# A change to a kernel

A Trainium2 kernel in Tile. Each change is traced through the code before it is run; then its result is given, and at the end why.

## The inputs

From the reference program:

~~~python
kernel_name = 'mk_conv_attn_hybrid_d2_conv_nhwc256_8cb289'
~~~

The reference program's inputs, by name, type and shape:

~~~text
x: float32 [8, 32, 32, 256]
L0_conv_conv_w: float32 [3, 3, 256, 192]
L0_conv_conv_b: float32 [192]
L0_conv_qkv_w: float32 [256, 192]
L0_conv_qkv_b: float32 [192]
L0_conv_attn_w: float32 [64, 64]
L0_conv_attn_b: float32 [64]
L0_conv_key_rel_w: float32 [63, 8]
L0_conv_key_rel_h: float32 [63, 8]
L1_attn_W_q: float32 [256, 128]
L1_attn_W_k: float32 [256, 128]
L1_attn_W_v: float32 [256, 128]
L1_attn_W_o: float32 [128, 256]
L1_attn_b_o: float32 [256]
L1_ffn_Wr: float32 [256, 8]
L1_ffn_br: float32 [8]
L1_ffn_W1: float32 [8, 256, 512]
L1_ffn_b1: float32 [8, 512]
L1_ffn_W2: float32 [8, 512, 256]
L1_ffn_b2: float32 [8, 256]
L1_ffn_gamma: float32 [256]
L1_ffn_beta: float32 [256]
~~~

## The kernel

This version passes the check below. Parts that the changes do not touch are left out, as marked.

~~~python
import math
from contextlib import ExitStack
from itertools import chain
import concourse.bass as bass
import concourse.tile as tile
from concourse import mybir
from concourse._compat import with_exitstack
from concourse.masks import make_identity
FP = mybir.dt.float32
I32 = mybir.dt.int32
AF = mybir.ActivationFunctionType
ALU = mybir.AluOpType
AX = mybir.AxisListType
PSUM = bass.MemoryType.PSUM
P = 128
B, HH, WW, C = 8, 32, 32, 256
S = HH * WW
NT = S // P
KC = C // P
NH, DH, DK = 8, 8, 64
HG = 4
NG = NH // HG
CO = C - DK
U = 128
E, F = 8, 512
NF = F // P
TOPK = 2
IB = 256
NIB = IB // P
GSIZE = 8
# ... lines 31 to 57 left out
):
# ... lines 59 to 61 left out
    const = ctx.enter_context(tc.tile_pool(name="const", bufs=1))
    keep = ctx.enter_context(tc.tile_pool(name="keep", bufs=1))
    mv2 = keep.tile([P, B, NT, 2], FP, tag="mv2", name="mv2")
    meanT = keep.tile([P, KC, B], FP, tag="meanT", name="meanT")
    dram = ctx.enter_context(tc.tile_pool(name="dram", bufs=1, space=bass.MemoryType.DRAM))
    Td = [dram.tile([P, NT, C], FP, tag=f"Td{b}", name=f"Td{b}") for b in range(B)]
    ident = const.tile([P, P], FP, tag="ident", name="ident")
    make_identity(nc, ident)
    ones = const.tile([P, P], FP, tag="ones", name="ones")
    nc.gpsimd.memset(ones, 1.0)
    def layer_stats(st, mv, n, eps):
        for i in range(n):
            nc.vector.bn_aggr(mv[:, i, :], st[:, i : i + 1, :])
        rs = mv[:, 0:n, 1:2]
        nc.vector.tensor_scalar(rs, rs, eps, None, ALU.add)
        nc.scalar.activation(rs, rs, AF.Sqrt)
        nc.vector.reciprocal(rs, rs)
    with ExitStack() as ph:
        wp = ph.enter_context(tc.tile_pool(name="wp", bufs=1))
        work = ph.enter_context(tc.tile_pool(name="work", bufs=1))
        drw = ph.enter_context(tc.tile_pool(name="drw", bufs=1, space=bass.MemoryType.DRAM))
        ps_lg = ph.enter_context(tc.tile_pool(name="ps_lg", bufs=2, space=PSUM))
        ps_st = ph.enter_context(tc.tile_pool(name="ps_st", bufs=3, space=PSUM))
        ps_po = ph.enter_context(tc.tile_pool(name="ps_po", bufs=1, space=PSUM))
        def load_image(b):
            t = work.tile([P, NT, C], FP, tag="T", name="T", bufs=2)
            eng = nc.gpsimd if b else nc.sync
            eng.dma_start(
                out=t.rearrange("p (r j) c -> p r j c", j=4), in_=xt[b].rearrange("(r p j) c -> p r j c", p=P, j=4)
            )
            return t
        T = {0: load_image(0)}
        def lg_tile(name):
            return ps_lg.tile([P, 2, 512], FP, tag="lg", name=name)
        def po_tile(name):
            return ps_po.tile([P, 512], FP, tag="po", name=name)
        def st_tile(name):
            return ps_st.tile([P, 512], FP, tag="st", name=name)
        raws = []
        for n, table in (("h", key_rel_h), ("w", key_rel_w)):
            raw = wp.tile([table.shape[0], DH], FP, tag=f"raw{n}", name=f"raw{n}")
            nc.scalar.dma_start(out=raw, in_=table)
            raws.append((n, raw))
        qkvw = wp.tile([P, KC, 3 * DK], FP, tag="qkvw", name="qkvw")
        nc.scalar.dma_start(out=qkvw, in_=qkv_w.rearrange("(k p) o -> p k o", p=P))
        kqb = wp.tile([P, 1], FP, tag="kqb", name="kqb")
        nc.sync.dma_start(out=kqb, in_=qkv_b[0 : 2 * DK].rearrange("(p o) -> p o", o=1))
        kqs = wp.tile([P, 1], FP, tag="kqs", name="kqs")
        nc.gpsimd.memset(kqs[0:DK, :], 1.0)
        nc.gpsimd.memset(kqs[DK : 2 * DK, :], DH**-0.5)
        kqbs = wp.tile([P, 1], FP, tag="kqbs", name="kqbs")
        nc.vector.tensor_tensor(kqbs, kqb, kqs, ALU.mult)
        vb = wp.tile([P, DK], FP, tag="vb", name="vb")
        nc.sync.dma_start(out=vb, in_=qkv_b[2 * DK :].partition_broadcast(P))
        l0b = wp.tile([P, 1, C], FP, tag="l0b", name="l0b")
        nc.sync.dma_start(out=l0b[:, 0, 0:CO], in_=conv_b.partition_broadcast(P))
        nc.sync.dma_start(out=l0b[:, 0, CO:C], in_=attn_b.partition_broadcast(P))
        taps = work.tile([P, 4096], FP, tag="F", name="taps", bufs=3)[:, 0 : 9 * KC * CO]
# ... lines 120 to 122 left out
        aw = wp.tile([DK, DK], FP, tag="aw", name="aw")
        nc.sync.dma_start(out=aw, in_=attn_w)
        wqkv1 = wp.tile([P, 3, KC, U], FP, tag="wqkv1", name="wqkv1")
        for i, w in enumerate((w_q, w_k, w_v)):
            nc.sync.dma_start(out=wqkv1[:, i], in_=w.rearrange("(k p) u -> p k u", p=P))
        wo = wp.tile([U, C], FP, tag="wo", name="wo")
        nc.sync.dma_start(out=wo, in_=w_o)
        bo = wp.tile([P, 1, C], FP, tag="bo", name="bo")
        nc.sync.dma_start(out=bo[:, 0, :], in_=b_o.partition_broadcast(P))
        gsel = wp.tile([P, P // GSIZE], FP, tag="gsel", name="gsel")
        nc.vector.tensor_reduce(gsel, ident.rearrange("p (g d) -> p g d", d=GSIZE), AX.X, ALU.add)
        gavg = wp.tile([P, P // GSIZE, GSIZE], FP, tag="gavg", name="gavg")
# ... lines 135 to 138 left out
        esel = wp.tile([P, 32], FP, tag="esel", name="esel")
        nc.vector.tensor_reduce(esel, ident.rearrange("p (c r) -> p r c", r=32), AX.X, ALU.add)
        hsel = wp.tile([P, HG], FP, tag="hsel", name="hsel")
        nc.vector.tensor_reduce(hsel, esel.rearrange("p (h d) -> p h d", d=DH), AX.X, ALU.add)
        mcols = []
        for i in range(2):
            mc = wp.tile([P, 4, 68], FP, tag=f"mcol{i}", name=f"mcol{i}")
            nc.gpsimd.memset(mc, 0.0)
            mcols.append(mc)
        tab = wp.tile([P, 1], FP, tag="tab", name="tab")
        vall = wp.tile([P, NT, (NH - 1) * (DH + 1) + 32], FP, tag="vall", name="vall")
        nc.gpsimd.memset(vall, 1.0)
        vown = vall[:, :, 0 : NH * (DH + 1)].rearrange("p t (h d) -> p t h d", d=DH + 1)
        NV, NQ = 6, WW // 4
        gdif = wp.tile([P, NV, KC, HH + 2, NQ], FP, tag="gdif", name="gdif")
        nc.gpsimd.memset(gdif, 0.0)
        gflat = gdif.rearrange("p v k h w -> p v k (h w)")
        def pt_tile(name):
            return work.tile([P, 2048], FP, tag="pt", name=name, bufs=4)
        def f_tile(name):
            return work.tile([P, 2, 4, 512], FP, tag="F", name=name, bufs=3)
        def tables():
            rel = []
            for n, raw in raws:
                M = raw.shape[0]
                rep = work.tile([P, 2048], FP, tag="pt", name=f"rep{n}", bufs=4)[0:M, 0:P].rearrange(
# ... lines 165 to 169 left out
                if n == "h":
                    bd = work.tile([P, 2048], FP, tag="pt", name="bdh", bufs=4)[:, 0 : M * HG]
                    bd = bd.rearrange("p (m h) -> p m h", h=HG)
                else:
                    bd = wp.tile([P, M, HG], FP, tag="bdw", name="bdw")
# ... lines 175 to 179 left out
            def half_w(rows, m, k):
                return bdw[rows, (m + 16 * k) * HG : (m + 16 * k + 16) * HG]
            NM = 48
            reld = wp.tile([P, NM, 16, HG], FP, tag="reld", name="reld")
            def reld_steps():
                nc.gpsimd.tensor_copy(reld4[:, :, 0, :], bdh[:, 0:NM, :])
                for j in range(1, 16):
                    eng = nc.vector if j % 2 else nc.gpsimd
                    eng.tensor_tensor(reld4[:, :, j, :], bdh[:, j : j + NM, :], bdh[:, 0:NM, :], ALU.subtract)
            reld4 = reld
            reld = reld.rearrange("p m j h -> p m (j h)")
            def half_h(rows, m, k):
                return reld[rows, m + 16 * k, :]
            return half_w, half_h, reld_steps
        def key_patterns():
            KM = []
            oh = wp.tile([P, 16 + DH], FP, tag="oh", name="oh")
            nc.vector.tensor_copy(oh[:, 0:1], esel[:, 0:1])
            nc.vector.tensor_tensor(oh[:, 1:16], esel[:, 1:16], esel[:, 0:1].to_broadcast([P, 15]), ALU.add)
            nc.vector.tensor_copy(oh[:, 16:24], esel[:, 24:32])
            for i in range(NG):
                km = wp.tile([P, 2, 4, P], FP, tag=f"km{i}", name=f"km{i}")
                for a in range(2):
                    kv = km[:, a].rearrange("p g (y x) -> p g y x", y=8)
                    for g in range(4):
                        nc.gpsimd.tensor_copy(kv[:, g], oh[:, 0:16].unsqueeze(1).to_broadcast([P, 8, 16]))
                        nc.gpsimd.tensor_tensor(
                            kv[:, g], kv[:, g], oh[:, 16:24].unsqueeze(2).to_broadcast([P, 8, 16]), ALU.add
                        )
                KM.append(km)
            return KM
        convw = wp.tile([P, NV, 3, KC * CO], FP, tag="convw", name="convw")
        def conv_weights(taps):
            taps = taps.rearrange("p (a b n) -> p b a n", a=3, b=3)
            w0, w1, w2 = (taps[:, i] for i in range(3))
            cw = [convw[:, v] for v in range(NV)]
            nc.scalar.mul(cw[4], w0, 0.25)
            nc.scalar.copy(cw[5], w2)
            nc.vector.tensor_tensor(cw[1], w0, w2, ALU.add)
            yield
            nc.vector.tensor_tensor(cw[0], cw[1], w1, ALU.add)
            nc.scalar.mul(cw[0], cw[0], -1.0 / 6)
            yield
            nc.vector.tensor_tensor(cw[1], cw[1], w1, ALU.subtract)
            nc.scalar.mul(cw[1], cw[1], -1.0 / 6)
            yield
            nc.vector.scalar_tensor_tensor(cw[3], w2, 4.0, w0, ALU.mult, ALU.add)
            yield
            nc.vector.scalar_tensor_tensor(cw[2], w1, 2.0, cw[3], ALU.mult, ALU.add)
            nc.scalar.mul(cw[2], cw[2], 1.0 / 24)
            yield
            nc.vector.scalar_tensor_tensor(cw[3], w1, -2.0, cw[3], ALU.mult, ALU.add)
            nc.scalar.mul(cw[3], cw[3], 1.0 / 24)
            yield
        def norm_steps(b, held):
            xT = pt_tile("xT").rearrange("p (k s) -> p k s", k=KC)
            st = work.tile([P, KC, 2, 6], FP, tag="gst", name="gst", bufs=2)
            mv = work.tile([P, KC, 2], FP, tag="gmv", name="gmv", bufs=2)
            for kc in range(KC):
                tp = lg_tile("tpx").rearrange("p q (j t) -> p (q j) t", j=4)
                for t in range(NT):
                    nc.tensor.transpose(tp[:, t, :], T[b][:, t, kc * P : (kc + 1) * P], ident)
                nc.vector.tensor_copy(xT[:, kc, :], tp.rearrange("p t k -> p (t k)"))
                for q in range(2):
                    nc.vector.bn_stats(st[:, kc, q, :], xT[:, kc, q * 512 : (q + 1) * 512])
                yield True
                nc.vector.bn_aggr(mv[:, kc, :], st[:, kc].rearrange("p q s -> p (q s)"))
            nc.gpsimd.tensor_tensor(T[b], T[b], l0b.to_broadcast([P, NT, C]), ALU.add)
            mean, var = mv[:, :, 0:1], mv[:, :, 1:2]
            pm = st_tile("pm")
            nc.tensor.matmul(pm[:, 0:KC], lhsT=gavg, rhs=mv[:, :, 0], start=True, stop=True)
            gm = work.tile([P, KC, 1], FP, tag="gm", name="gm", bufs=2)
            nc.vector.tensor_copy(gm[:, :, 0], pm[:, 0:KC])
            dm = work.tile([P, KC, 1], FP, tag="dm", name="dm", bufs=2)
            nc.vector.tensor_tensor(dm, mean, gm, ALU.subtract)
            nc.vector.tensor_tensor(dm, dm, dm, ALU.mult)
            nc.vector.tensor_tensor(dm, dm, var, ALU.add)
            yield True
            pv = st_tile("pv")
            nc.tensor.matmul(pv[:, 0:KC], lhsT=gavg, rhs=dm[:, :, 0], start=True, stop=True)
            gr = work.tile([P, KC], FP, tag="gr", name="gr", bufs=2)
            nc.vector.tensor_scalar(gr, pv[:, 0:KC], 1e-5, None, ALU.add)
            nc.scalar.activation(gr, gr, AF.Sqrt)
            nc.vector.reciprocal(gr, gr)
            xn = f_tile("x").rearrange("p a e s -> p (a e s)")[:, 0 : KC * S]
            xn = xn.rearrange("p (k a c j x) -> p k a c j x", k=KC, a=2, j=4, x=16)
            for kc in range(KC):
                for a in range(2):
                    nc.vector.tensor_scalar(
                        xn[:, kc, a],
                        xT[:, kc, a * 512 : (a + 1) * 512].rearrange("p (j x c) -> p c j x", j=4, x=16),
                        gm[:, kc, :],
                        gr[:, kc : kc + 1],
                        ALU.subtract,
                        ALU.mult,
                    )
            held["xn"] = xn
        def by_fours(xn):
            two = nc.vector.tensor_tensor
            def stt(out, one, factor, two):
                for a in range(2):
                    nc.vector.scalar_tensor_tensor(out[:, a], one[:, a], factor, two[:, a], ALU.mult, ALU.add)
            for part in range(2):
                for kc in range(KC):
                    d1, d2, d3, d4 = (xn[:, kc, :, :, j].rearrange("p a c x -> p a x c") for j in range(4))
                    v = [gdif[:, i, kc, 1 : HH + 1, :].rearrange("p (a x) c -> p a x c", a=2) for i in range(NV)]
                    if part == 0:
                        stt(v[2], d2, -4.0, d4)
                        yield
                        stt(v[3], d1, -4.0, d3)
                        yield
                        two(v[4], d4, d2, ALU.subtract)
                        two(v[5], d3, d1, ALU.subtract)
                        yield
                        two(v[0], v[2], v[3], ALU.add)
                        two(v[1], v[2], v[3], ALU.subtract)
                        yield
                        continue
                    stt(v[2], v[5], 2.0, v[4])
                    yield
                    stt(v[3], v[5], -2.0, v[4])
                    yield
                    stt(v[4], d2, -4.0, v[4])
                    yield
                    stt(v[4][:, :, :, 1:NQ], d4[:, :, :, 0 : NQ - 1], 4.0, v[4][:, :, :, 1:NQ])
                    yield
                    nc.vector.tensor_scalar(v[5], v[5], -4.0, None, ALU.mult)
                    two(v[5], v[5], d3, ALU.subtract)
                    two(v[5][:, :, :, 0 : NQ - 1], v[5][:, :, :, 0 : NQ - 1], d1[:, :, :, 1:NQ], ALU.add)
                    yield
        def input_steps(b, held):
            xn = held["xn"].rearrange("p k a c j x -> p k (a c j x)")
            kq = work.tile([P, S], FP, tag="kq", name="kq")
            pv = st_tile("pvv").rearrange("p (j c) -> p j c", c=DK)
            for q in range(2):
# ... lines 315 to 335 left out
                for j in range(4 * q, 4 * q + 4):
                    for kc in range(KC):
                        nc.tensor.matmul(
                            pv[:, j, :],
                            lhsT=xn[:, kc, j * P : (j + 1) * P],
                            rhs=qkvw[:, kc, 2 * DK : 3 * DK],
                            start=kc == 0,
                            stop=kc == KC - 1,
                        )
                    if j + 1 < NT:
                        yield 0.43, 0
            for g in range(NG):
                for a in range(2):
                    for hl in range(HG):
                        r = 32 * ((hl + 2 * a) % HG) + 16
                        h = g * HG + hl
                        nc.sync.dma_start(
                            out=KM[g][r : r + DH, a].rearrange("p e k -> p (e k)"),
                            in_=kq[h * DH : (h + 1) * DH, a * 512 : (a + 1) * 512],
                        )
            nc.vector.tensor_tensor(
                vown[:, :, :, 0:DH],
                pv.rearrange("p j (h d) -> p j h d", d=DH),
                vb.rearrange("p (h d) -> p h d", d=DH).unsqueeze(1).to_broadcast([P, NT, NH, DH]),
                ALU.add,
            )
            yield 0.43, 2
            kqv = kq.rearrange("p (x y) -> p x y", y=WW)
            rh = [work.tile([P, S], FP, tag="rh", name="rh", bufs=2) for _ in range(NG)]
            rw = f_tile("rw").rearrange("p a e s -> p (a e s)")
            rw = [rw[:, g * S : (g + 1) * S] for g in range(NG)]
            rwd = [drw.tile([P, S], FP, tag="rwd", name="rwd", bufs=2 * NG) for _ in range(NG)]
            rwq = work.tile([P, NT, NG, P], FP, tag="rwq", name="rwq")
            held.update(kq=kq, rh=rh, rwd=rwd, rwq=rwq)
            for which in range(2):
                for half in range(2):
                    prs = lg_tile("prel")
                    for i in range(16):
                        a = half * 16 + i
                        for g in range(NG):
                            rows = slice(DK + 32 * g, DK + 32 * g + 32)
                            dst = prs[:, g, i * 32 : (i + 1) * 32]
                            if which == 0:
                                table, mov, m = half_w, kqv[rows, :, a], WW - 1 - a
                            else:
                                table, mov, m = half_h, kqv[rows, a, :], HH - 1 - a
                            for k in range(2):
# ... lines 383 to 385 left out
                        if i == 7:
                            yield 1.4, 4 - which * half
                    for g in range(NG):
                        if which == 0:
                            dst = rw[g].rearrange("p (x y) -> p y x", y=WW)[:, half * 16 : half * 16 + 16, :]
                            src = prs[:, g, :].rearrange("p (y x) -> p y x", x=HH)
                        else:
                            dst, src = rh[g][:, half * 512 : (half + 1) * 512], prs[:, g, :]
                        if g == 0:
                            nc.vector.tensor_copy(dst, src)
                        else:
                            nc.scalar.copy(dst, src)
                    if which == 0 and half == 1:
                        for g in range(NG):
                            nc.sync.dma_start(out=rwd[g], in_=rw[g])
                    yield 1.4, 4 - which * half
            for t2 in range(NT // 2):
                tp = st_tile("tpw").rearrange("p (t g c) -> p t g c", t=2, g=NG)
# ... lines 404 to 407 left out
                if t2 % 2:
                    nc.vector.tensor_copy(rwq[:, t2 * 2 : t2 * 2 + 2], tp)
                else:
                    nc.scalar.copy(rwq[:, t2 * 2 : t2 * 2 + 2], tp)
                yield 0.43, 0
            held["units"] = [Unit(0, kq, rh, rwd)]
        def conv_steps(b, place):
            n = 3 * KC
            for r in range(2):
                four = T[b][:, 4 * r : 4 * r + 4, 0:CO]
                for pair in range(3):
                    pc = place[0]("pc")[:, 0 : 2 * CO].rearrange("p (v o) -> p v o", v=2)
                    for v in range(2):
                        for i in range(n):
                            dy, kc = divmod(i, KC)
                            at = (16 * r + dy) * NQ
                            nc.tensor.matmul(
                                pc[:, v, :],
                                lhsT=gflat[:, 2 * pair + v, kc, at : at + P],
                                rhs=convw[:, 2 * pair + v, dy, kc * CO : (kc + 1) * CO],
                                start=i == 0,
                                stop=i == n - 1,
                            )
                            if v and i == n - 1:
                                m = work.tile([P, 2, CO], FP, tag="m", name="m", bufs=2)
                                nc.scalar.copy(m, pc)
                                add = nc.gpsimd.tensor_tensor
                                if pair == 2:
                                    add(four[:, 0:4:3], four[:, 0:4:3], m, ALU.add)
                                else:
                                    sd = work.tile([P, 2, CO], FP, tag="sd", name="sd")
                                    add(sd[:, 0], m[:, 0], m[:, 1], ALU.add)
                                    add(sd[:, 1], m[:, 0], m[:, 1], ALU.subtract)
                                    if pair:
                                        nc.scalar.mul(sd[:, 1], sd[:, 1], 2.0)
                                    add(four[:, 0:2], four[:, 0:2], sd, ALU.add)
                                    if pair:
                                        nc.scalar.mul(m, sd, 4.0)
                                        sd = m
                                    add(four[:, 2:4], four[:, 2:4], sd, ALU.add)
                            yield
        class Unit:
            def __init__(self, n, kq, rh, rwd):
                self.g, self.half = divmod(n, 2)
                g, cols = self.g, slice(self.half * 512, self.half * 512 + 512)
                self.rh = rh[g][:, cols]
                self.F = f_tile("F")
                for a in range(2):
                    for hl in range(HG):
                        r = 32 * ((hl + 2 * a) % HG)
                        h = g * HG + hl
                        nc.sync.dma_start(
                            out=self.F[r : r + 16, a],
                            in_=rh[g][a * 64 + hl : a * 64 + 64 : HG, cols].unsqueeze(1).to_broadcast([16, 4, 512]),
                        )
                        nc.sync.dma_start(
                            out=self.F[r + 16 : r + 24, a],
                            in_=kq[DK + h * DH : DK + (h + 1) * DH, cols].unsqueeze(1).to_broadcast([DH, 4, 512]),
                        )
                for a in range(2):
                    for hl in range(HG):
                        r = 32 * ((hl + 2 * a) % HG)
                        nc.sync.dma_start(
                            out=self.F[r + 24 : r + 32, a],
                            in_=rwd[g].rearrange("(e j h) s -> h j e s", e=4, h=HG)[hl, :, :, cols],
                        )
                self.mx = work.tile([P, 4, HG], FP, tag="mx", name="mx", bufs=2)
                self.pts = {}
                self.po = None
            def score(self, n, rwq):
                i, hl = divmod(n, HG)
                if hl == 0:
                    self.my = work.tile([P, WW, HG], FP, tag="my", name="my", bufs=2)
                my = self.my
                lg = lg_tile("lg")
                for a in range(2):
                    r = 32 * ((hl + 2 * a) % HG)
                    nc.tensor.matmul(
                        lg[:, a, :],
# ... lines 487 to 491 left out
                nc.vector.tensor_reduce(
                    my[:, :, hl], lg.rearrange("p a (y x) -> p y a x", y=WW), AX.XY, ALU.max
                )
                if hl == HG - 1:
                    nc.vector.tensor_tensor(
                        my, my, rwq[:, self.half * 4 + i, self.g].rearrange("p (y h) -> p y h", h=HG), ALU.add
                    )
                    nc.vector.tensor_reduce(self.mx[:, i, :], my.rearrange("p y h -> p h y"), AX.X, ALU.max)
            def fold(self, n):
                mc = mcols[n % 2]
                for c in (0, 64):
                    nc.vector.tensor_scalar(mc[:, :, c : c + HG], self.mx, -1.0, None, ALU.mult)
                pm = st_tile("pmx")
                for i in range(4):
                    nc.tensor.transpose(pm[0:68, i * P : (i + 1) * P], mc[:, i, :], ident)
                mb = work.tile([P, 512], FP, tag="mb", name="mb")
                nc.vector.tensor_tensor(mb[0:68], pm[0:68], self.rh[0:68], ALU.add)
                F = self.F
                for a, r, c in ((0, slice(0, P, 32), slice(0, 4)), (1, slice(64, P, 32), slice(64, 66)), (1, slice(0, 64, 32), slice(66, 68))):
                    k = c.stop - c.start
                    nc.sync.dma_start(out=F[r, a], in_=mb[c].unsqueeze(1).to_broadcast([k, 4, 512]))
# ... lines 513 to 528 left out
            def gather(self, j, parts):
# ... lines 530 to 541 left out
                if parts[-1] == 3:
                    pt = self.pts.pop(j)
                    if j == NT - 1:
                        self.close()
                        if self.g == NG - 1 and self.half:
                            nc.scalar.activation(tab, pt[:, 3, 0:1], AF.Sqrt)
            def close(self):
                self.os = work.tile([P, 512], FP, tag="os", name="os")
                nc.scalar.copy(
                    self.os.rearrange("p (j t) -> p j t", j=4), self.po.rearrange("p (t j) -> p j t", j=4)
                )
            def settle(self, at):
# ... lines 554 to 557 left out
                rc = work.tile([P, 4, HG, 1], FP, tag="rc", name="rc", bufs=2)
                nc.vector.reciprocal(rc, pav[:, :, :, DH : DH + 1])
                nc.vector.tensor_tensor(
                    at[:, self.half * 4 : self.half * 4 + 4, self.g * 32 : self.g * 32 + 32].rearrange(
                        "p i (h d) -> p i h d", d=DH
                    ),
                    pav[:, :, :, 0:DH],
                    rc.to_broadcast([P, 4, HG, DH]),
                    ALU.mult,
                )
        NU = 2 * NG
        LAG = 2
        def conv_layer_attention(b, units, kq, rh, rwd, rwq, conv, early, ahead, more):
            at = work.tile([P, NT, DK], FP, tag="at", name="at")
            units.append(Unit(1, kq, rh, rwd))
            left = conv.left
            lead = NT + LAG
            first = min(left, 3 * KC)
            conv.run(first)
            left -= first
            for s in range(NU * NT + lead + 2):
                u, j = divmod(s, NT)
                w, k = divmod(s - lead, NT)
                g, l = divmod(s - lead - 1, NT)
                score, weigh, gather = u < NU, 0 <= w < NU, 0 <= g < NU
                if score:
                    units[u].score(2 * j, rwq)
                    if weigh:
                        units[w].weigh(k, (1,), st_tile)
                        units[w].weigh(k, (3,), st_tile)
                    if gather and l:
                        units[g].gather(l, (0, 1))
                    units[u].score(2 * j + 1, rwq)
                    if weigh:
                        units[w].weigh(k, (0,), st_tile)
                        units[w].weigh(k, (2,), st_tile)
                    if gather:
                        units[g].gather(l, (2, 3) if l else (0, 1, 2, 3))
                else:
                    if weigh:
                        units[w].weigh(k, (0,), st_tile)
                        units[w].weigh(k, (2,), st_tile)
                        units[w].weigh(k, (1, 3), lg_tile)
                    if gather:
                        units[g].gather(l, (0, 1, 2, 3))
                if g == NU:
                    more(KC, 0)
                if 0 <= g and g <= NU and l == 0 and g > 0:
                    units[g - 1].settle(at)
                if g == NU:
                    more(NT // 2, 0)
                if not weigh:
                    todo = -(-left // (lead - s))
                    conv.run(todo)
                    left -= todo
                if s == 5:
                    early()
                if s > NU * NT:
                    next(ahead, None)
                if s % NT == 0 and 0 < u <= NU:
                    units[u - 1].fold(u - 1)
                if s % NT == 0 and 0 < u < NU - 1:
                    units.append(Unit(u + 1, kq, rh, rwd))
            aT = pt_tile("aT")[0:DK, 0:S]
            for q in range(2):
                tp = st_tile("tpa").rearrange("p (j t) -> p j t", j=4)
                for j in range(4):
                    nc.tensor.transpose(tp[0:DK, j, :], at[:, q * 4 + j, :], ident)
                dst, src = aT[:, q * 512 : (q + 1) * 512], tp[0:DK].rearrange("p j t -> p (j t)")
                if q == 0:
                    nc.vector.tensor_copy(dst, src)
                else:
                    nc.scalar.copy(dst, src)
            more(KC, 0)
            pp = st_tile("pp").rearrange("p (t c) -> p t c", c=DK)
            for t in range(NT):
                nc.tensor.matmul(pp[:, t, :], lhsT=aT[:, t * P : (t + 1) * P], rhs=aw, start=True, stop=True)
            nc.vector.tensor_tensor(T[b][:, :, CO:C], pp, T[b][:, :, CO:C], ALU.add)
            more(0, 4)
        def attention_layer(b, fill, whole):
            st = work.tile([P, NT, 6], FP, tag="lst", name="lst")
            mv = work.tile([P, NT, 2], FP, tag="lmv", name="lmv")
# ... lines 640 to 645 left out
            for q in range(2):
                tps = [st_tile("tpn").rearrange("p (j t) -> p j t", j=4) for _ in range(KC)]
                for j in range(4):
                    t = q * 4 + j
                    n = work.tile([P, C], FP, tag="n", name="n", bufs=2)
# ... lines 651 to 695 left out
            rs = work.tile([P, NT, 1], FP, tag="rs", name="rs")
            rc = work.tile([P, NT, 1], FP, tag="rc1", name="rc1")
            pts = {}
            st2 = work.tile([P, NT, 6], FP, tag="lst", name="lst2")
            def scores(i):
# ... lines 701 to 710 left out
                nm = work.tile([P, 1], FP, tag="nm", name="nm", bufs=4)
# ... lines 712 to 727 left out
            def gather(ib):
                po = po_tile("po1")
                pt = pts.pop(ib)
                for jc in range(NT):
                    nc.tensor.matmul(
                        po[:, 0:IB], lhsT=v1[:, jc, :], rhs=pt[:, jc, :], start=jc == 0, stop=jc == NT - 1
                    )
                os = work.tile([P, 512], FP, tag="os", name="os1")[:, 0:IB]
                nc.scalar.copy(os, po[:, 0:IB])
                two = slice(ib * NIB, ib * NIB + NIB)
                nc.vector.reciprocal(rc[:, two], rs[:, two])
                return os
            def project(ib, os):
                pa = st_tile("pa1").rearrange("p (i c) -> p i c", c=C)
                for i in range(NIB):
                    nc.tensor.matmul(pa[:, i, :], lhsT=os[:, i * P : (i + 1) * P], rhs=wo, start=True, stop=True)
                for i in range(NIB):
                    t = ib * NIB + i
                    tt = T[b][:, t, :]
                    nc.vector.scalar_tensor_tensor(tt, pa[:, i, :], rc[:, t, :], tt, ALU.mult, ALU.add)
                    nc.vector.bn_stats(st2[:, t, :], tt)
                    nc.vector.bn_aggr(mv2[:, b, t, :], st2[:, t : t + 1, :])
# ... lines 750 to 772 left out
            mr = work.tile([P, NT], FP, tag="mr", name="mr")
            nc.vector.tensor_tensor(mr, m[:, :, 0], m[:, :, 1], ALU.mult)
            acc = work.tile([P, C], FP, tag="n", name="acc", bufs=2)
            if b + 1 < B:
                part = work.tile([P, C], FP, tag="n", name="part", bufs=2)
# ... lines 778 to 788 left out
        def token_mean(b, acc, mr):
            pmt = st_tile("pmt")
            for kc in range(KC):
                nc.tensor.matmul(
                    pmt[:, kc : kc + 1], lhsT=acc[:, kc * P : (kc + 1) * P], rhs=ones[:, 0:1], start=True, stop=True
                )
            nc.tensor.matmul(pmt[:, KC : KC + NT], lhsT=ones, rhs=mr, start=True, stop=True)
            mrs = work.tile([P, 1], FP, tag="mrs", name="mrs")
            nc.vector.tensor_reduce(mrs, pmt[:, KC : KC + NT], AX.X, ALU.add)
            nc.vector.tensor_scalar(meanT[:, :, b], pmt[:, 0:KC], mrs, 1.0 / S, ALU.subtract, ALU.mult)
        class Conv:
            def __init__(self, b):
                self.place = [po_tile]
                self.steps = conv_steps(b, self.place)
                self.left = 2 * NV * 3 * KC if b < B else 0
            def run(self, n):
                n = min(n, self.left)
                for _ in range(n):
                    next(self.steps)
                self.left -= n
            def whole(self):
                self.run(self.left % (6 * KC))
        with tc.manual_schedule(engines={mybir.EngineType.PE, mybir.EngineType.DVE}):
            held = {}
            half_w, half_h, reld_steps = tables()
            for _ in norm_steps(0, held):
                pass
            KM = key_patterns()
            steps = input_steps(0, held)
            for _ in range(4 + NT):
                next(steps)
            reld_steps()
            other = chain(by_fours(held["xn"]), conv_weights(taps))
            for _ in steps:
                for _ in range(3):
                    next(other, None)
            for _ in other:
                pass
        with tc.manual_schedule(engines={mybir.EngineType.PE}):
            conv = Conv(0)
            means = []
            for b in range(B):
# ... lines 831 to 833 left out
                def early():
                    if means:
                        token_mean(*means.pop())
                def ahead():
                    yield from norm_steps(b + 1, held)
                now, held = held, {}
                conv.place[0] = st_tile
                steps = iter(()) if last else input_steps(b + 1, held)
                following = Conv(b + 1)
                def more(n, products):
                    for _ in range(n):
                        next(steps, None)
                    if products and not last:
                        for _ in by_fours(held["xn"]):
                            pass
                    following.run(products)
# ... lines 850 to 858 left out
                def fill(us):
                    while us > 0:
                        took, products = next(steps, (None, None))
                        if took is None:
                            break
                        us -= took
                        conv.run(products)
# ... lines 866 to 869 left out
    small = ctx.enter_context(tc.tile_pool(name="small", bufs=1))
    fw = ctx.enter_context(tc.tile_pool(name="fw", bufs=2))
    work = ctx.enter_context(tc.tile_pool(name="fwork", bufs=2))
    ps_t = ctx.enter_context(tc.tile_pool(name="ps_t", bufs=2, space=PSUM))
    ps_h = ctx.enter_context(tc.tile_pool(name="ps_h", bufs=3, space=PSUM))
    ps_y = ctx.enter_context(tc.tile_pool(name="ps_y", bufs=3, space=PSUM))
    wr = small.tile([P, KC, E], FP, tag="wr", name="wr")
    nc.sync.dma_start(out=wr, in_=w_r.rearrange("(k p) e -> p k e", p=P))
    br = small.tile([B, E], FP, tag="br", name="br")
    nc.sync.dma_start(out=br, in_=b_r.partition_broadcast(B))
    b1sb = small.tile([E, F], FP, tag="b1sb", name="b1sb")
    nc.sync.dma_start(out=b1sb, in_=b1)
    b2sb = small.tile([E, C], FP, tag="b2sb", name="b2sb")
    nc.sync.dma_start(out=b2sb, in_=b2)
    gam = small.tile([P, C], FP, tag="gam", name="gam")
    nc.sync.dma_start(out=gam, in_=gamma.partition_broadcast(P))
    bet = small.tile([P, 1, C], FP, tag="bet", name="bet")
    nc.sync.dma_start(out=bet[:, 0, :], in_=beta.partition_broadcast(P))
    iota_i = small.tile([B, E], I32, tag="iota_i", name="iota_i")
    nc.gpsimd.iota(iota_i, pattern=[[1, E]], base=0, channel_multiplier=0)
    iota = small.tile([B, E], FP, tag="iota", name="iota")
    nc.vector.tensor_copy(iota, iota_i)
    def sm(shape, name):
        return small.tile(shape, FP, tag=name, name=name)
    plog = ps_t.tile([P, 512], FP, tag="t", name="plog")
    for kc in range(KC):
# ... lines 896 to 898 left out
    def softmax(dst, src, name):
        n = src.shape[1]
        m, d, s = sm([B, 1], f"{name}_m"), sm([B, n], f"{name}_d"), sm([B, 1], f"{name}_s")
        nc.vector.tensor_reduce(m, src, AX.X, ALU.max)
        nc.vector.tensor_scalar(d, src, m, None, ALU.subtract)
        nc.scalar.activation(dst, d, AF.Exp, accum_out=s)
        nc.vector.reciprocal(s, s)
        nc.vector.tensor_scalar(dst, dst, s, None, ALU.mult)
        return d
    rw = sm([B, E], "rw")
    softmax(rw, logits, "sm1")
    pload = ps_t.tile([P, 512], FP, tag="t", name="pload")
# ... lines 911 to 945 left out
    prow = ps_t.tile([P, 512], FP, tag="t", name="prow")
    pw = ps_t.tile([P, 512], FP, tag="t", name="pw")
# ... lines 948 to 956 left out
    idx_i = small.tile([1, TOPK * B], I32, tag="idx_i", name="idx_i")
# ... lines 958 to 963 left out
    ptr = ps_t.tile([P, 512], FP, tag="t", name="ptr")
# ... lines 965 to 970 left out
    pb = ps_t.tile([P, NF, TOPK * B], FP, tag="t", name="pb")
# ... lines 972 to 977 left out
    def load_image(b):
        t = work.tile([P, NT, C], FP, tag="T2", name="T2")
        nc.sync.dma_start(out=t, in_=Td[b])
        return t
    def load_experts(b):
        ws = []
        for k in range(TOPK):
            n = k * B + b
            e = nc.sync.value_load(idx_i[0:1, n : n + 1], min_val=0, max_val=E - 1)
            w1t = fw.tile([P, KC, F], FP, tag=f"w1_{k}", name=f"w1_{k}")
# ... lines 988 to 990 left out
            w2t = fw.tile([P, NF, C], FP, tag=f"w2_{k}", name=f"w2_{k}")
# ... lines 992 to 996 left out
    def scale_experts(b, ws):
        for k in range(TOPK):
            w2t = ws[k][1]
            nc.gpsimd.tensor_scalar(w2t, w2t, wbc[:, k * B + b : k * B + b + 1], None, ALU.mult)
# ... lines 1001 to 1004 left out
    for b in range(B):
# ... lines 1006 to 1009 left out
        n2 = work.tile([P, NT, C], FP, tag="n2", name="n2")
        n2T = work.tile([P, KC, S], FP, tag="n2T", name="n2T")
# ... lines 1012 to 1015 left out
        for kc in range(KC):
            for q in range(2):
                tp = ps_t.tile([P, 4, P], FP, tag="t", name="tp2")
# ... lines 1019 to 1026 left out
        pbr = ps_y.tile([P, C], FP, tag="y", name="pbr")
        nc.tensor.matmul(pbr, lhsT=dbc[:, b, :], rhs=b2sb, start=True, stop=True)
        bias = work.tile([P, 1, C], FP, tag="bias", name="bias")
# ... lines 1030 to 1036 left out
        for q in range(2):
            hT = work.tile([P, TOPK * NF, 512], FP, tag="hT", name="hT")
            for k in range(TOPK):
                for f in range(NF):
                    phd = ps_h.tile([P, 512], FP, tag="h", name="phd")
# ... lines 1042 to 1052 left out
            r = work.tile([P, 4, C], FP, tag="r", name="r")
            st = work.tile([P, 4, 6], FP, tag="fst", name="fst")
            mv = work.tile([P, 4, 2], FP, tag="fmv", name="fmv")
            for j in range(4):
                py = ps_y.tile([P, C], FP, tag="y", name="py")
# ... lines 1058 to 1069 left out
            y = work.tile([P, 4, C], FP, tag="yo", name="yo")
# ... lines 1071 to 1079 left out
_INS = [
# ... lines 1081 to 1103 left out
_OUTS = [((8, 32, 32, 256), "float32")]
def kernel(**inputs):
# ... lines 1106 to 1112 left out
    for name in _INS:
        a = _np.ascontiguousarray(inputs[name])
        arrays[f"in_{name}_dram"] = a
        args.append(nc.dram_tensor(f"in_{name}_dram", a.shape, _mybir.dt.from_np(a.dtype), kind="ExternalInput").ap())
    for i, (shape, dtype) in enumerate(_OUTS):
        dt = _mybir.dt.from_np(_np.dtype(dtype))
        args.append(nc.dram_tensor(f"out_{i}_dram", shape, dt, kind="ExternalOutput").ap())
# ... lines 1120 to 1124 left out
~~~

## The check

Each version is built for the chip and then run in the instruction-level simulator with its race detector on. The run must end, and the outputs must be finite and agree with the reference within bounds. A version can fail by a data race, a semaphore race, a deadlock, NaN or inf, wrong values, a read of memory that it has not written, or a refusal by the build. The simulator fills memory that was never written with NaN and refuses most reads of bytes that still belong to an earlier tile. Tile gives a tile its slot at its first write; tiles of one tag take their slots in the order in which the code first writes them, while other ready work may be reordered; a deadlock over slots is found when the kernel is built.

## Change 1, to the kernel above

~~~diff
--- before.py
+++ after.py
@@ -366,7 +366,7 @@
             rw = [rw[:, g * S : (g + 1) * S] for g in range(NG)]
             rwd = [drw.tile([P, S], FP, tag="rwd", name="rwd", bufs=2 * NG) for _ in range(NG)]
             rwq = work.tile([P, NT, NG, P], FP, tag="rwq", name="rwq")
-            held.update(kq=kq, rh=rh, rwd=rwd, rwq=rwq)
+            held.update(kq=kq, rh=rh, rwd=rwd, rwq=rwq, units=[Unit(0, kq)])
             for which in range(2):
                 for half in range(2):
                     prs = lg_tile("prel")
@@ -410,7 +410,7 @@
                 else:
                     nc.scalar.copy(rwq[:, t2 * 2 : t2 * 2 + 2], tp)
                 yield 0.43, 0
-            held["units"] = [Unit(0, kq, rh, rwd)]
+            held["units"][0].relate(rh, rwd)
         def conv_steps(b, place):
             n = 3 * KC
             for r in range(2):
@@ -447,30 +447,31 @@
                                     add(four[:, 2:4], four[:, 2:4], sd, ALU.add)
                             yield
         class Unit:
-            def __init__(self, n, kq, rh, rwd):
+            def __init__(self, n, kq):
                 self.g, self.half = divmod(n, 2)
-                g, cols = self.g, slice(self.half * 512, self.half * 512 + 512)
+                self.cols = slice(self.half * 512, self.half * 512 + 512)
+                self.F = f_tile("F")
+                for a, hl, r in self.places():
+                    h = self.g * HG + hl
+                    nc.sync.dma_start(
+                        out=self.F[r + 16 : r + 24, a],
+                        in_=kq[DK + h * DH : DK + (h + 1) * DH, self.cols].unsqueeze(1).to_broadcast([DH, 4, 512]),
+                    )
+            def places(self):
+                return [(a, hl, 32 * ((hl + 2 * a) % HG)) for a in range(2) for hl in range(HG)]
+            def relate(self, rh, rwd):
+                g, cols = self.g, self.cols
                 self.rh = rh[g][:, cols]
-                self.F = f_tile("F")
-                for a in range(2):
-                    for hl in range(HG):
-                        r = 32 * ((hl + 2 * a) % HG)
-                        h = g * HG + hl
-                        nc.sync.dma_start(
-                            out=self.F[r : r + 16, a],
-                            in_=rh[g][a * 64 + hl : a * 64 + 64 : HG, cols].unsqueeze(1).to_broadcast([16, 4, 512]),
-                        )
-                        nc.sync.dma_start(
-                            out=self.F[r + 16 : r + 24, a],
-                            in_=kq[DK + h * DH : DK + (h + 1) * DH, cols].unsqueeze(1).to_broadcast([DH, 4, 512]),
-                        )
-                for a in range(2):
-                    for hl in range(HG):
-                        r = 32 * ((hl + 2 * a) % HG)
-                        nc.sync.dma_start(
-                            out=self.F[r + 24 : r + 32, a],
-                            in_=rwd[g].rearrange("(e j h) s -> h j e s", e=4, h=HG)[hl, :, :, cols],
-                        )
+                for a, hl, r in self.places():
+                    nc.sync.dma_start(
+                        out=self.F[r : r + 16, a],
+                        in_=rh[g][a * 64 + hl : a * 64 + 64 : HG, cols].unsqueeze(1).to_broadcast([16, 4, 512]),
+                    )
+                for a, hl, r in self.places():
+                    nc.sync.dma_start(
+                        out=self.F[r + 24 : r + 32, a],
+                        in_=rwd[g].rearrange("(e j h) s -> h j e s", e=4, h=HG)[hl, :, :, cols],
+                    )
                 self.mx = work.tile([P, 4, HG], FP, tag="mx", name="mx", bufs=2)
                 self.pts = {}
                 self.po = None
@@ -569,10 +570,11 @@
         LAG = 2
         def conv_layer_attention(b, units, kq, rh, rwd, rwq, conv, early, ahead, more):
             at = work.tile([P, NT, DK], FP, tag="at", name="at")
-            units.append(Unit(1, kq, rh, rwd))
+            units.append(Unit(1, kq))
+            units[1].relate(rh, rwd)
             left = conv.left
             lead = NT + LAG
-            first = min(left, 3 * KC)
+            first = max(0, left - 3 * lead)
             conv.run(first)
             left -= first
             for s in range(NU * NT + lead + 2):
@@ -617,7 +619,8 @@
                 if s % NT == 0 and 0 < u <= NU:
                     units[u - 1].fold(u - 1)
                 if s % NT == 0 and 0 < u < NU - 1:
-                    units.append(Unit(u + 1, kq, rh, rwd))
+                    units.append(Unit(u + 1, kq))
+                    units[u + 1].relate(rh, rwd)
             aT = pt_tile("aT")[0:DK, 0:S]
             for q in range(2):
                 tp = st_tile("tpa").rearrange("p (j t) -> p j t", j=4)
@@ -814,13 +817,11 @@
             for _ in norm_steps(0, held):
                 pass
             KM = key_patterns()
+            reld_steps()
             steps = input_steps(0, held)
-            for _ in range(4 + NT):
-                next(steps)
-            reld_steps()
-            other = chain(by_fours(held["xn"]), conv_weights(taps))
-            for _ in steps:
-                for _ in range(3):
+            other = chain(conv_weights(taps), by_fours(held["xn"]))
+            for n, _ in enumerate(steps):
+                for _ in range(1 if n < 4 + NT else 2):
                     next(other, None)
             for _ in other:
                 pass
~~~

### Trace

1. Hunks in order.
- Hunk 1: `Unit(0, kq)` is created right after `rw`, `rwd`, `rwq` in `input_steps`; touches tag "F" (`bufs=3`), `kq`.
- Hunk 2: at the end of `input_steps`, only `relate(rh, rwd)` is called; DMAs into F rows r..r+16 and r+24..r+32, tag "mx".
- Hunk 3: `Unit.__init__` keeps `f_tile("F")` and the `kq` DMAs (rows r+16..r+24); `relate` takes the `rh` and `rwd` DMAs.
- Hunk 4: unit 1 is built by two calls; `first = max(0, left - 3 * lead)`; touches `conv.run`, PSUM tag "st", `T[b]`.
- Hunk 5: units 2 and 3 are built by two calls.
- Hunk 6: prologue: `reld_steps()` moves ahead of `input_steps`; `conv_weights` goes ahead of `by_fours`; 1 step per yield for n < 12, then 2. Touches `taps`, `xn`, `convw`, `gdif`, DVE and PE order.

Partly left out: `input_steps` lines 315 to 335 and 404 to 407, `score`, `weigh`, `gather`, `settle`, the loop lines 850 to 869.

2. Hunk 3, coverage of F. `places()` gives for a=0 r = 0, 32, 64, 96 and for a=1 r = 64, 96, 0, 32, as in the old loops. Each block gets rows +0..16 from `rh`, +16..24 from `kq` rows 64+8h..72+8h, +24..32 from `rwd`. All 128 partitions of both `a` are written before `score`, because `relate` runs before any `score`. `self.rh`, `self.mx`, `self.pts` and `self.po` are set in `relate`. The DMA patterns and the sync queue are unchanged. Hunks 4 and 5 call both halves back to back, so units 1 to 3 only reorder disjoint row writes.

3. Is `kq` complete at the new place of unit 0? The KM DMAs already read `kq[..., a * 512 : (a + 1) * 512]` for both halves above it, and the relative matmuls read rows 64..128 just below it. The writer is in the left-out lines, which come earlier in the function than the new call. Closed.

4. Tag "F" in the prologue. First writes: `taps` (slot 1), `xn` (slot 2, DVE in `norm_steps`). Old order after that: `rw` (slot 3), then F0 at the end. New order: F0 is first written by the sync DMAs at hunk 1, and `rw` is first written later by `nc.vector.tensor_copy(dst, src)` after `which=0, half=0`. So F0 is third, `rw` fourth. F0 cannot be released before `relate`, which needs `rwd`, which needs `rw`. Question: is `taps` or `xn` released by work that precedes the `rw` copy on the hand-ordered DVE?

5. Count of yields. `conv_weights` has 6 yields; all reads of `taps` (`w0`, `w1`, `w2`) lie before the sixth. The printed v loop yields 3+4 = 7 times (j = 0..6), and `yield 0.43, 2` adds one: at least 8 yields before `rw`. Each gives one `next(other)`, so n = 0..5 finish `conv_weights`. Its last reads are DVE `scalar_tensor_tensor` and ScalarE ops that depend only on `taps`. `taps` is thus released before the `rw` copy, and `rw` takes its slot. The swap in `chain` closes this. `by_fours` (8+10 = 18 yields) reads `xn` and writes `gdif`; leftovers run in `for _ in other`, before `Conv(0)`.

6. `reld_steps()` moved. It reads `bdh`, built in `tables()` earlier, and writes `reld`, read only by `half_h` later. `bdh` holds a "pt" slot (`bufs=4`): reph, bdh, repw, xT make four, and `bdh` is now released sooner. The GpSimd and DVE ops write disjoint `j` slices of one tile, tracked by Tile.

7. Tag "F" in the steady state, image b to b+1. Order of first writes from F1 to rw': F1, F2 (s=8), F3 (s=16), xn', then new F0', rw' (old: rw', F0'). With lead = 10: unit 2's last `weigh` is at s = 33 (w=2, k=7), unit 3's at s = 41. F3 takes F0's slot (last weigh s=17; `fold(1)` at s=16 writes F1, not F3); this wait is unchanged. `next(ahead)` runs for s > 32: yields at s=33, 34, 35, and xn' is written at s=36, into F1's slot (free since s=25). `more` runs when g == NU: s - 11 = 32, so s = 43 only, since the range ends at 32+10+2 = 44. All `input_steps` work therefore follows s = 41, when F2 and F3 have no further printed PE reader. F0' takes F2's slot and rw' takes F3's. Live set: xn', F0', rw' = 3.

8. Next allocations: `qkv` and `pr` in `attention_layer`, then F1' in the next `conv_layer_attention`. `qkv` and `pr` need xn' and rw' free; F1' then needs `qkv` or `pr`, which are last read in `attention_layer`. rw' is read by the `rwd` DMAs and by whatever lines 404 to 407 read, all inside `input_steps`, which the `fill` calls run to its end before `qkv` and which must end before `held["units"][0]` is related; the old code needed its end too, for `held["units"]`. xn' is released by `by_fours` in `more(0, 4)`. Both are free. The last image has `steps = iter(())`, so no F0' is made.

9. Early kq DMAs on the sync queue. For F0' they wait for a slot that unit 2's weighs release; those need `fold(2)` DMAs (s=24), issued earlier on the same queue. `fold(3)` at s=32 also precedes them. The `rwd` stores that follow them do not feed F2's release. No cycle appears. `kq` (`bufs=1`) of b+1 is first written after unit 3 of image b read the old one at s=16, unchanged.

10. `first`. Conv steps total 2·6·6 = 72; a PSUM tile `pc` spans 12 steps. The remainder runs at s = 0..9 (`if not weigh`), `todo = ceil(left / (lead - s))`, reaching 0 at s=9; at s = 42, 43 left = 0 gives todo = 0. For b=0: left = 72, first = 42, then 3 per trip; old: 6, then about 7. For left ≤ 30, first = 0. In s = 0..9 `pc` sits in tag "st" (`bufs=3`) while `token_mean` (s=5, `pmt`) and `fold(0)` (s=8, `pmx`) each take one short-lived tile. With left=30: 42 done, so the open group ends at s=1, the next covers s=2..5, the last s=6..9. At most one `pc` plus one other is live, each `pc` has its own bank, and its v=0 group has stopped before v=1 starts, so no `start=True` clears an open group's bits. A `pc` left open on "po" closes by s=9, before the first `gather` at s=11. The sum of steps and their order are unchanged, so the additions into `T[b]` are the same.

11. Weighing. No semaphore is hand-written, no space grows, no new operand kind appears. The riskiest new access is the first write of `rw`, now behind F0 in tag "F": in the prologue it is closed by `chain(conv_weights(taps), by_fours(held["xn"]))`, in the steady state by `if g == NU: more(KC, 0)`, which places it after s=41. A slot deadlock is the remaining risk. The forecast is a pass.

Verdict before the run: it passes the check (chance of passing: 85 in 100).

### Result

The version passed the check.

## Why change 1 passed

A near version deadlocked:

~~~text
DeadlockException: Deadlock detected!
Tile T_2800 (needed by I-2801, InstDMACopy from kernel.py::89) is waiting for a slot of tag 'T' (without tag= or offset=, a tile's tag is its name) of pool 'work' (bufs=2); all of that tag's slots are held by T_695, T_97.
Tile prel_510 (needed by I-511, InstMatmult from kernel.py::383) is waiting for a slot of tag 'lg' of pool 'ps_lg' (bufs=2); all of that tag's slots are held by prel_355, prel_431.
Tile rw_342 (needed by I-425, InstTensorCopy from kernel.py::395) is waiting for a slot of tag 'F' of pool 'work' (bufs=3); all of that tag's slots are held by F_346, taps_117, x_212.
[cut]
~~~

From that version to this one (the hunks that bear on the fault; one other is left out):

~~~diff
--- before.py
+++ after.py
@@ -822,5 +820,5 @@
             reld_steps()
             steps = input_steps(0, held)
-            other = chain(by_fours(held["xn"]), conv_weights(taps))
+            other = chain(conv_weights(taps), by_fours(held["xn"]))
             for n, _ in enumerate(steps):
                 for _ in range(1 if n < 4 + NT else 2):
~~~

The place most open to failure is tag "F" (`bufs=3`) in the prologue. The change makes unit 0's `f_tile("F")` the third tile written, after `taps` and `xn`, and `rw` the fourth. Unit 0's tile stays live past `relate(rh, rwd)` to `fold`, which both write it, and `rwd` is copied from `rw`. So `taps` or `xn` must be released before the VectorE copy into `rw`, and that block orders VectorE by hand (`tc.manual_schedule`).

`other = chain(conv_weights(taps), by_fours(held["xn"]))` provides this. `conv_weights` has 6 yields, all reads of `taps` precede the sixth, and at least 8 yields of `input_steps` come before the relative loop.

The near version put `by_fours` first. It has 8 + 10 = 18 yields, and its last read of `xn` precedes the last one. With 12 yields before the relative loop (likely, from `4 + NT`; some are left out) and one more, at `if i == 7`, before the copy, only 12·1 + 1·2 = 14 steps are issued. The message matches: `rw_342` waits with slots "held by F_346, taps_117, x_212". The `prel_510` wait on "lg" likely follows from that stalled copy. The old kernel had the same chain order, but `rw` was third there and had a free slot.

The message fits Tile's rule that a slot frees only after the last access to its tile.

On a chip. No chip run of this version is shown, and a pass in the simulator leaves that open.

The trace in hindsight. Steps 4 and 5 decided it: they put unit 0's tile third and `rw` fourth in tag "F" and closed the risk on the swapped `chain`. The near version's message names the same three holders. No step that the verdict rests on is found false. One clause of step 8 likely is: `by_fours` in `more(0, 4)` is not the last reader of xn'. The `more` calls before it take 2 + 4 + 2 = 8 steps of `input_steps`, so if 12 come before the relative loop, matmuls with `lhsT=xn[:, kc, j * P : (j + 1) * P]` still follow. They lie inside `input_steps`, which ends in the `fill` calls before `qkv`, so the conclusion of step 8 stands. Step 3 rested on left-out lines for the writer of `kq`; steps 7 and 8 rested on the left-out `weigh`, the transposes into `tpw`, the left-out lines of `attention_layer` and the loop that calls `conv_layer_attention`. The pass settles the slot deadlock left open in step 11, since the build finds such cycles.

To carry over. When a change moves a tile's first write earlier within a shared tag, list the tag's holders at each later first write. Then count generator yields to confirm that one holder's last access does not wait behind that write on a hand-ordered engine.
